# A change to a kernel

A Trainium2 kernel in raw Bass. Each change is traced through the code before it is run; then its result is given, and at the end why.

## The inputs

From the reference program:

~~~python
kernel_name = 'mk_gnn_preln_d4_gnn_r8_c96fd2'
~~~

The reference program's inputs, by name, type and shape:

~~~text
x: float32 [12500, 96]
src: int32 [200000]
dst: int32 [200000]
edge_attr_96: float32 [200000, 96]
L0_gnn_W0: float32 [2, 96, 96]
L0_gnn_b0: float32 [2, 96]
L0_gnn_W1: float32 [2, 96, 96]
L0_gnn_b1: float32 [2, 96]
L0_gnn_W2: float32 [2, 192, 96]
L0_gnn_b2: float32 [2, 96]
L1_gnn_W: float32 [96, 96]
L1_gnn_b: float32 [96]
L2_gnn_W1: float32 [96, 96]
L2_gnn_b1: float32 [96]
L2_gnn_W2: float32 [96, 96]
L2_gnn_b2: float32 [96]
L2_gnn_W3: float32 [96, 96]
L2_gnn_b3: float32 [96]
L3_gnn_Wm1: float32 [192, 96]
L3_gnn_bm1: float32 [96]
L3_gnn_Wm2: float32 [96, 96]
L3_gnn_bm2: float32 [96]
L3_gnn_Wu1: float32 [192, 96]
L3_gnn_bu1: float32 [96]
L3_gnn_Wu2: float32 [96, 96]
L3_gnn_bu2: float32 [96]
~~~

## The kernel

This version passes the check below. Parts that the changes do not touch are left out, as marked.

~~~python
from contextlib import ExitStack
import concourse.bass as bass
from concourse import mybir
F32 = mybir.dt.float32
I32 = mybir.dt.int32
I16 = mybir.dt.int16
F16 = mybir.dt.float16
BF16 = mybir.dt.bfloat16
FP8 = mybir.dt.float8e4
U8 = mybir.dt.uint8
ALU = mybir.AluOpType
ACT = mybir.ActivationFunctionType
AX = mybir.AxisListType.X
N, D = 12500, 96
E = 200000
NT = 98
NPAD = NT * 128
P = 128
TPG = 8
GE = P * TPG
GROUPS = -(-E // GE)
LAST = E - GE
MASKED = (GROUPS * GE - E) // TPG
TAIL = (GROUPS - 1) * GE
TAIL_TILES, TAIL_ROWS = -(-(E - TAIL) // P), (E - TAIL) % P
SHORT = 16 * (TPG - TAIL_TILES)
TAIL_WHOLE = TAIL + (E - TAIL) // P * P
WIN = 128
# ... lines 29 to 35 stand in the diff
TURNS, SLOTS, SIDE = 11, 8, 5
AC = 7
ACW = NT // AC * WIN
LOADS = ((0, 4), (4, 3))
LOADED = [m for m, n in LOADS]
FAR = -1.0e6
# ... lines 42 to 45 left out
WINDOWS = DB * WPB
# ... lines 47 to 58 left out
SETUP_FD = 8
SETUP_ROWS = SETUP_FD + 7
SETUP_T = SETUP_ROWS + 2 + BATCHES + 2
SETUP_EXTRA = SETUP_T + 3 + 18 + 4
SETUP_ROWI = SETUP_EXTRA + 2 + 6
SETUP_TURNED = SETUP_ROWI + 1
# ... lines 65 to 75 stand in the diff
TURN_BATCH_AT = {32 * c - 20 + (FIRST_GROUP_QUAD - 32 * c + 22) % 5 + 5 * n: (c, n) for c in range(1, BATCHES) for n in range(2)}
LEAD = 5
PW, PQ = 3 * D + 2, 3 * D
TURN_AT = 3
HALVES, UNITS = 2, 2 * TURNS
UNIT_AT = 4
# ... lines 82 to 88 stand in the diff
       "clr": (0, 1, 1, 0, 0, 0, 1), "xc": (1, 1, 2, 1, 0, 0, 1), "sq": (1, 1, 2, 1, 0, 0, 1),
       "var": (1, 1, 2, 1, 0, 0, 1), "sd": (1, 1, 2, 1, 0, 0, 1), "read": (0, 1, 1, 1, 1, 1, 1),
       "chain": (3, 3, 7, 5, 1, 1, 6), "h": (1,) * 7, "hi": (1,) * 6 + (0,), "r1": (1,) * 6 + (0,),
       "mid": (1,) * 6 + (0,), "lo": (1,) * 6 + (0,), "tab": (1,) * 7, "par": (0, 1, 1, 1, 1, 1, 0),
       "tr": (0, 0, 0, 1, 1, 1, 1), "ev": (0, 0, 0, 1, 1, 1, 1), "pq": (0,) * 6 + (1,), "pqc": (0,) * 6 + (1,),
       "xl": (0, 0, 1, 1, 0, 0, 1), "res": (0, 0, 1, 1, 0, 0, 1), "ht": (0,) * 6 + (1,), "q": (0,) * 6 + (1,)}
def build(nc, t, out):
    ctx = ExitStack()
    with ctx:
# ... lines 98 to 109 left out
        newparts = [nc.dram_tensor(f"newparts{k}", (P, NT * PQ), BF16, kind="Internal").ap() for k in range(2)]
        part_rows = [parts.rearrange("p (j q) -> (p j) q", q=PQ) for parts in newparts]
        t2 = nc.dram_tensor("t2", (T2_ROWS, 2 * P), I32, kind="Internal").ap()
        dpad = nc.dram_tensor("dpad", (1, 3 * P), I32, kind="Internal").ap()
        amat = nc.dram_tensor("amat", (DB * P * NT * WIN, 1), U8, kind="Internal").ap()
        amat_rows = amat.rearrange("(r n) a -> r (n a)", n=NT * WIN)
        AGG = sb("AGG", [D + 1, N + WIN])
        PARTS = sb("PARTS", [P, NT * PW], BF16)
        SRC = sb("SRC", [P, (GROUPS + 1) * TPG], I32)
        REL = sb("REL", [P, (GROUPS + 1) * TPG])
        GF = sb("GF", [P, PLACE * TPG * (D + 1)])
        G = GF[:, :].rearrange("p (k i f) -> p k i f", k=PLACE, i=TPG)
# ... lines 122 to 134 left out
        GP = [place.bitcast(BF16).rearrange("p (i q) -> p i q", i=TPG) for place in (
# ... lines 136 to 139 left out
        AB = [work[:, 2048 + k * ACW // 4:2048 + (k + 1) * ACW // 4].bitcast(U8) for k in range(AC)]
        AB_BYTES = work[:, 2048:2048 + AC * ACW // 4].bitcast(U8)
        DSB = [work[:, 11400 + k * (D + 1):11400 + (k + 1) * (D + 1)] for k in range(3)]
        BLK = [work[:, k:k + (NT + 1) * WIN // 4].bitcast(FP8) for k in (2048, 8232)]
        OH = [work[:, k * TPG * WIN:(k + 1) * TPG * WIN].rearrange("p (i w) -> p i w", i=TPG) for k in range(2)]
        OHB = [work[:, k * TPG * WIN // 2:(k + 1) * TPG * WIN // 2].bitcast(BF16).rearrange("p (i w) -> p i w", i=TPG)
# ... lines 146 to 166 left out
        ident = sb("ident", [P, P])
# ... lines 168 to 190 left out
        RB = sb("RB", [P, 2 * P], I32)
        LOWS = work[:, 5216:5216 + P].bitcast(I32)
# ... lines 193 to 205 left out
        FREE = [KEYC, ADDR, MULT]
# ... lines 207 to 209 left out
        WSB = [FREE[1][:, 3 * P + (3 + k) * D:3 * P + (4 + k) * D] for k in range(2)]
# ... lines 211 to 224 left out
        PS = ctx.enter_context(nc.psum_tensor("PS", [P, 8, 512], F32))
# ... lines 226 to 235 left out
        S = {name: sem(f"n_{name}") for name in PER}
        R = {name: sem(f"r_{name}") for name in PER if PER[name][1]}
# ... lines 238 to 243 left out
        p_ld = [sem(f"p_ld{m}") for m in range(AC)]
# ... lines 245 to 262 left out
        e_rows = [sem(f"e_rows{k}") for k in range(PLACE)]
        f_oh, f_sum, f_acc = (sem(n) for n in ("f_oh", "f_sum", "f_acc"))
        f_cp, f_turn = sem("f_cp"), sem("f_turn")
        s_src = sem("s_src")
        f_rows = [sem(f"f_rows{k}") for k in range(PLACE)]
# ... lines 268 to 275 left out
        d_turn = sem("d_turn")
        d_add = sem("d_add")
        x_rows = [sem("x_rows0"), sem("x_rows1")]
        x_idx, x_sub, x_oh, x_sum, x_acc = (
            sem(n) for n in ("x_idx", "x_sub", "x_oh", "x_sum", "x_acc"))
        x_ld, x_turn, x_oht, x_pre, x_rel, x_out, x_msg = (
            sem(n) for n in ("x_ld", "x_turn", "x_oht", "x_pre", "x_rel", "x_out", "x_msg"))
        TURN_B, PRE_B, OUT_B = (4, 3), ((5, 6), (2, 3)), (1, 7)
# ... lines 284 to 294 stand in the diff
        NONE = "the tables are built on the chip from destinations in range"
        def at(s, name, phase):
            return 0 if s is R else UNITS * sum(PER[name][:phase])
        def prev(s, name, phase, v):
            return v * PER[name][phase] + (at(s, name, phase) + 1)
        def this(s, name, phase, v, n=0):
            return v * PER[name][phase] + (at(s, name, phase) + n + 2)
        def done(s, name, phase):
            return at(s, name, phase) + UNITS * PER[name][phase] + 1
# ... lines 304 to 307 left out
        def tiles(half, u):
            if half == 0:
                return u * 5, 5, u * 2
            return u * 4 + SPLIT, 3 if isinstance(u, int) and u == TURNS - 1 else 4, u * 2 + 1
        def block_nodes(d):
            return (d + SPLIT if d < HEAD else d - HEAD) * WIN
        def place_of(g):
            return (g + SKIP) % PLACE
        def landed(g, passes=0):
            whole = (g + SKIP) // PLACE + (place_of(g) >= SKIP)
            every = -(-(GG + SKIP - place_of(g)) // PLACE) - (place_of(g) < SKIP)
            return (passes * every + whole) * 16 * TPG
        def rows_dram(ap, t0, n):
            return ap[bass.ds(t0 * P, n * P), :].rearrange("(j p) f -> p j f", p=P)
        def fours(f):
            return 4 if not isinstance(f, int) or f < FOURS else NT % 4
        def u3(ap, n):
            return ap[:, 0:n * D].rearrange("p (j f) -> p j f", f=D)
        def apart(phase, half, u):
            return phase > 0 and half == 1 and isinstance(u, int) and u == TURNS - 1
        def beside_last(half, u):
            return half == 1 and isinstance(u, int) and u == TURNS - 2
        def stat(s, name, phase, half, u, part):
            if isinstance(u, int) and u == TURNS - 1 and PER[name][phase] == 2:
# ... lines 332 to 343 left out
        def prod_of(bank, n):
            return PS[:, bank, 0:n * D].rearrange("p (j f) -> p j f", f=D)
        def turned_at(banks_of, j):
            return PS[0:D, banks_of[1], j * P:(j + 1) * P] if j < 4 else PS[0:D, banks_of[0], 0:P]
        def parts_of(phase, half, u):
            t0, n, _ = tiles(half, u)
            rows = (PARTS[:, bass.ds(t0 * PW, n * PW)].rearrange("p (j q) -> p j q", q=PW) if phase == 0 else
                    buffers(phase, half, u)[4][:, 0:n * PQ].rearrange("p (j q) -> p j q", q=PQ))
# ... lines 352 to 360 left out
        def _(sp):
# ... lines 362 to 366 left out
            first = (GROUPS - 1) * GE
# ... lines 368 to 403 left out
            for name, dst in (("dst", REL[:, :].bitcast(I32)), ("src", SRC[:, :])):
# ... lines 405 to 416 left out
                sp.dma_start(tail[:, TAIL_TILES:TPG],
                             t[name][0:P * (TPG - TAIL_TILES)].rearrange("(p i) -> p i", p=P)).then_inc(s_edges, 16)
            def load_pieces(d, b0, m, n):
                sp.wait_ge(d_mm, d * AC + (b0 * AC + m + n))
# ... lines 421 to 430 left out
            def new_parts(a):
                with sp.If(fast > 0):
                    for k in range(2):
                        sp.wait_ge(a_st[k], 16 * ((DB + 1 - k) // 2))
                    sp.wait_ge(S["par"], prev16(S, "par", a, UNITS - 3))
                    for m in range(AC):
                        sp.wait_ge(d_mm, a * DB * AC + m + 1)
# ... lines 438 to 461 left out
            with sp.If(fast > 0):
                sp.wait_ge(f_acc, 2 + GG)
                sp.wait_ge(d_add, 1 + DB)
# ... lines 465 to 468 left out
            sp.dma_start(degs, AGG[D:D + 1, 0:NPAD]).then_inc(s_deg, 16)
# ... lines 470 to 483 left out
            def table_window(g, k, reused=True):
# ... lines 485 to 487 left out
                sp.dma_start(QW[:, k, :], qtable[bass.ds(base, WIN), :]).then_inc(e_q[k], 16)
            def edge_loads(g, row, k):
                sp.wait_ge(e_sum, g + 1)
                if isinstance(g, int) and g == GROUPS - 1:
                    whole, rest = t["edge_attr_96"][TAIL:TAIL_WHOLE, :], t["edge_attr_96"][TAIL_WHOLE:E, :]
                    sp.dma_start(ATTR[k % 2][:, 0:(TAIL_TILES - 1) * D].rearrange("p (i f) -> p i f", f=D),
                                 whole.rearrange("(i p) f -> p i f", p=P)).then_inc(e_attr[k % 2], 16)
# ... lines 495 to 509 left out
            def turned_rows(f):
                n = fours(f)
                sp.dma_start(HT[:, 0:n * P], hturned[:, bass.ds(f * (4 * P), n * P)]).then_inc(z_ht, 16)
                sp.dma_start(XF[:, 0:n * D], xres[:, bass.ds(f * (4 * D), n * D)]).then_inc(z_xl, 16)
# ... lines 514 to 552 left out
            with sp.Else():
                edge_network(False)
                with sp.If(n_extra > 0):
                    sp.wait_ge(e_acc, 2 + GROUPS)
                    with sp.Fori(0, EXTRA) as j:
# ... lines 558 to 561 left out
                        sp.dma_start(QW[:, 0, :], qtable[bass.ds(base, WIN), :]).then_inc(x_ld, 16)
# ... lines 563 to 572 left out
        def _(pool):
# ... lines 574 to 577 left out
            pool.memset(ident[:, :], 0.0).then_inc(s_const, 1)
# ... lines 579 to 599 left out
            def gather(a, k, i, landed):
                pool.indirect_dma_start(G[:, k, i, 0:D], None, table_rows[a % 2],
                                        bass.IndirectOffsetOnAxis(ap=IDX[:, k, i:i + 1], axis=0)).then_inc(landed, 16)
# ... lines 603 to 611 left out
            def gather_tile(a, k, tile, i, landed):
                pool.indirect_dma_start(G[:, k, i, 0:D], None, table_rows[a % 2],
                                        bass.IndirectOffsetOnAxis(ap=SRC[:, tile:tile + 1], axis=0)).then_inc(landed, 16)
            def rows_of(a, g, i):
                if i == 0 and a * GG + g > 1:
                    pool.wait_ge(f_sum, a * GG + g - 1)
                if a == 0:
                    gather_tile(a, place_of(g), (DG + g) * TPG + i, i, f_rows[place_of(g)])
                else:
                    tile = (DG + g) * TPG + i
                    pool.indirect_dma_start(GP[place_of(g)][:, i, :], None, part_rows[a % 2],
                                            bass.IndirectOffsetOnAxis(ap=SRC[:, tile:tile + 1], axis=0)
                                            ).then_inc(f_rows[place_of(g)], 16)
            def tiles_of(g, groups):
# ... lines 626 to 641 left out
            def aggregation(a):
# ... lines 643 to 645 left out
                with pool.If(fast > 0):
                    if a == 1:
                        for k in range(2):
                            pool.wait_ge(a_st[k], 16 * ((DB + 1 - k) // 2))
# ... lines 650 to 658 left out
            def edge_network():
                pool.wait_ge(S["tab"], 16 * done(S, "tab", 6))
                pool.nop(nofuse=True)
                for g in range(GROUPS):
                    if g >= PLACE:
                        pool.wait_ge(e_pre, 2 * (g - PLACE + 1))
# ... lines 665 to 676 left out
        def _(act):
# ... lines 678 to 696 left out
            act.sem_inc(S["ev"], 1)
# ... lines 698 to 703 left out
            def copy_turned_parts(s, phase, half, u):
                t0, n, v = tiles(half, u)
                hts, at_banks = buffers(phase, half, u)[3], banks(phase, half, u)
# ... lines 707 to 712 left out
                last.then_inc(s["hts"], 1)
# ... lines 714 to 738 left out
            def store_rows(s, phase, half, u):
# ... lines 740 to 745 left out
                act.dma_start(tables[phase % 2][:, bass.ds(t0 * D, n * D)], h[:, 0:n * D]).then_inc(s["tab"], 16)
                if PHASES[phase] == "l2c":
                    act.dma_start(rows_dram(qtable, t0, n), u3(qb, n)).then_inc(s["q"], 16)
                if PHASES[phase] in ("l0b", "l1", "l2c"):
                    act.dma_start(xres[:, bass.ds(t0 * D, n * D)], xl[:, 0:n * D]).then_inc(s["res"], 16)
# ... lines 751 to 771 left out
            def evict(phase, half, u):
                t0, n, v = tiles(half, u)
                hts, at_banks = buffers(phase, half, u)[3], banks(phase, half, u)
# ... lines 775 to 787 left out
                last.then_inc(S["ev"], 1)
                if PHASES[phase] == "l2c":
                    act.wait_ge(S["ev"], this(S, "ev", phase, v))
                    act.dma_start(hturned[:, bass.ds(t0 * P, n * P)], hts[0:D, 0:n * P]).then_inc(S["ht"], 16)
            def load_x(phase, half, u, first=False):
# ... lines 793 to 799 left out
                if PHASES[phase] != "l0b":
                    act.dma_start(xl[:, 0:n * D], xres[:, bass.ds(t0 * D, n * D)]).then_inc(loaded, 16)
# ... lines 802 to 817 left out
            def step(s, phase, q, half, u):
                name = PHASES[phase]
                if name in ("l0a", "l0b") and q == 0:
                    copy_turned_parts(s, phase, half, u)
                if q == 0:
                    stage(s, phase, half, u)
                    clear(s, phase, half, u)
                if name in ("l0a", "l0b", "l1", "l2c") and q == 1:
                    square(s, phase, half, u)
                    root(s, phase, half, u)
                if name == "l0b" and q == 2:
                    square(s, phase, half, u, 1)
                    root(s, phase, half, u, 1)
                if name != "l2c" and q == (2 if name == "l0b" else 1):
                    store_rows(s, phase, half, u)
                    first_part(s, phase, half, u)
                if name != "l2c" and q == (3 if name == "l0b" else 2):
                    second_part(s, phase, half, u)
                if name in ("l1", "l2a", "l2b") and q == 2 or name == "l2c" and q == 1:
                    evict(phase, half, u)
                if name != "l2c" and q == (2 if name == "l0a" else 3):
                    store_parts(s, phase, half, u)
                if name == "l2c" and q == 3:
                    store_rows(s, phase, half, u)
                if q == 3:
                    next_x(phase, half, u)
# ... lines 844 to 898 left out
            def place_quad(q):
# ... lines 900 to 904 left out
                if q % QUADS == 0 and b >= 2:
                    act.wait_ge(d_mm, AC * b)
                    act.wait_ge(a_st[b % 2], 16 * (b // 2))
                    act.wait_ge(b_chk, 2 * b - 3)
                blocks = BLK[(b + 1) % 2].rearrange("p (j k) -> p j k", k=WIN)
                for w in range(4 * q, 4 * q + 4):
                    at_col = w % WPB * WN
                    act.wait_ge(b_mm, w + 1)
                    act.activation(blocks[:, :, at_col:at_col + WN],
                                   PS[:, BUILD_B[w % 3], 0:MW + WN].rearrange("p (j k) -> p j k", k=WN), ACT.Copy,
                                   saturate=False).then_inc(b_ev, 1)
            def first_pass():
                at_r = {0: (0, stage_clear), 1: (0, copy_turned_parts), 4: (0, square), 6: (0, root),
                        8: (0, rows_and_first), 10: (0, second_part), 12: (0, store_parts)}
                for q in range(DB * QUADS):
                    place_quad(q + QUADS)
                    i, r = divmod(q - FIRST_QUAD, SIDE * QUADS)
                    if i <= 0:
                        continue
                    for half, r0 in enumerate((6, 22)):
                        if r == r0 and half == 0:
                            act.wait_ge(d_add, 1 + HEAD + SIDE * i)
                        if r == r0 and half == 1:
                            act.wait_ge(f_acc, 2 + SLOTS * i + UNIT_AT - SKIP)
                        if r - r0 in at_r:
                            at_r[r - r0][1](S, 1, half, i - 1)
                act.wait_ge(d_add, 1 + DB)
                act.wait_ge(f_acc, 2 + GG)
# ... lines 933 to 939 left out
                first_part(s, phase, half, u)
            def nodes(s, phase):
                with act.Fori(0, TURNS - 1) as u:
                    for half in range(HALVES):
                        unit(s, phase, half, u)
# ... lines 945 to 967 stand in the diff
            def degrees():
                act.wait_ge(s_dv, DEGREES)
                act.activation(DINV[:, :], DEG[:, :], ACT.Sqrt).then_inc(s_rt, 1)
            def index(g, k, when, used, done, first=0):
                act.wait_ge(used, when)
                act.nop(nofuse=True)
                act.activation(IDX[:, k, :], SRC[:, bass.ds(g * TPG + first * TPG, TPG)], ACT.Copy).then_inc(done, 1)
            def indices(a):
                with act.Fori(0, GROUPS // 2) as i:
# ... lines 977 to 988 left out
            def edge_network(units):
                def group(g, k):
                    act.wait_ge(e_out, g * 2 + 2)
                    if isinstance(g, int) and g == GROUPS - 1:
                        relu(g * 2, k % 2, e_pre, e_rel, 1, TAIL_TILES * P)
# ... lines 994 to 1011 left out
            def extras(a):
                with act.If(n_extra > 0):
# ... lines 1014 to 1017 left out
                    with act.Fori(0, EXTRA) as j:
# ... lines 1019 to 1021 left out
                        act.activation(IDX[:, 0, :], SRC[:, bass.ds(g * TPG, TPG)], ACT.Copy).then_inc(x_idx, 1)
# ... lines 1023 to 1035 left out
            with act.If(fast == 0):
                act.wait_ge(f_sum, 2 + GG)
# ... lines 1038 to 1045 left out
            for a in range(1, 6):
                if a == 1:
                    for k in range(2):
                        act.wait_ge(a_st[k], 16 * ((DB + 1 - k) // 2))
# ... lines 1050 to 1073 left out
        def _(dve):
# ... lines 1075 to 1198 left out
            def edge_lists():
                dve.wait_ge(s_edges, 16 * 12)
                link(dve.tensor_copy(REL[:, :], REL[:, :].bitcast(I32)))
                every = REL[:, 0:GROUPS * TPG].rearrange("p (g i) -> p g i", i=TPG)
# ... lines 1203 to 1209 left out
            def then(s, phase, v, n, ins):
                n[0] += 1
                if phase and isinstance(v, int) and v == UNITS - 1:
                    own, first = (r_last, 0) if s is R else (n_last, sum(PER["chain"][1:phase]))
                    ins.then_inc(own, 1)
                    dve.wait_ge(own, first + n[0])
                    return
                first = 0 if s is R else at(s, "chain", phase) - sum(PER["chain"][1:phase])
                ins.then_inc(s["chain"], 1)
                dve.wait_ge(s["chain"], v * PER["chain"][phase] + (first + n[0]))
            def centred(s, phase, half, u, n, src):
# ... lines 1221 to 1224 left out
                dve.tensor_tensor(xc, src, per_node(mean, size), ALU.add).then_inc(s["xc"], 1)
            def variance(s, phase, half, u, part=0):
# ... lines 1227 to 1229 left out
                dve.reduce_sum(cols[1][:, 0:size], u3(sq, size), AX).then_inc(s["var"], 1)
# ... lines 1231 to 1248 left out
            def begin(s, phase, half, u, n, part=0):
# ... lines 1250 to 1254 left out
                if part == 0:
# ... lines 1256 to 1260 left out
                    dve.tensor_tensor(xc, prod, per_node(scale[:, bass.ds(t0, size)], size), ALU.mult
                                      ).then_inc(s["read"], 1)
                    dve.wait_ge(s["read"], this(s, "read", phase, v))
# ... lines 1264 to 1272 left out
            def finish(s, phase, half, u, n, part=0):
# ... lines 1274 to 1281 left out
                if name == "l0a":
# ... lines 1283 to 1285 left out
                    dve.sem_inc(s["read"], 1)
                    return
                if name == "l0b" and part == 0:
                    dve.tensor_tensor(xc, prod, per_node(inv, size), ALU.mult).then_inc(s["read"], 1)
                    dve.wait_ge(s["read"], this(s, "read", phase, v))
# ... lines 1291 to 1347 left out
            def step(s, phase, q, after, half, u):
                name = PHASES[phase]
                if name == "l0b":
                    if after and q in (1, 2):
                        chain(s, phase, half, u, q - 1)
                elif q == 1 and after == (name != "l2c"):
                    chain(s, phase, half, u)
                if not after:
                    return
                if name == "l2c":
                    if q == 3:
                        halves(half, u)
                    return
                if q == (3 if name == "l0b" else 2):
                    rest(s, phase, half, u)
                if q == (2 if name == "l0a" else 3):
                    third_part(s, phase, half, u)
# ... lines 1365 to 1368 left out
            def nodes(s, phase):
# ... lines 1370 to 1428 left out
            def prepare(c):
                to, low, whole, left = RB[:, 0:P], LOWS, RB[:, P:2 * P], [0]
# ... lines 1431 to 1442 left out
                to, low, whole = (ap.bitcast(F32) for ap in (to, low, whole))
# ... lines 1444 to 1449 left out
                dve.tensor_tensor(low, low, to, ALU.add).then_inc(b_prep, 1)
# ... lines 1451 to 1454 left out
            def make_quad(q):
# ... lines 1456 to 1464 left out
                slots = SLOT16[c % 2][:, 4 * q % P:4 * q % P + 4]
# ... lines 1466 to 1472 left out
            def accumulate(rows, base, sums):
                window = AGG[0:rows, bass.ds(base, WIN)]
                return dve.tensor_tensor(window, window, sums, ALU.add)
            def messages(k, v, outs, done, first=0):
                for b in range(2):
                    dve.wait_ge(outs, v + (b + 1 + first))
# ... lines 1479 to 1482 left out
            def ready(a):
                if a in (1, 2, 6):
                    dve.wait_ge(S["clr"], done(S, "clr", a))
                elif a:
                    dve.wait_ge(S["ev"], done(S, "ev", a))
            def make(g, k, when, used, done, first=0, places=PLACES, tiles_of=OH):
                dve.wait_ge(used, when)
                one_hot(tiles_of[k], REL[:, bass.ds(g * TPG + first * TPG, TPG)], places).then_inc(done, 1)
            def add(g, k, v, sums, accs, rows, net=False, first=0, dense=None):
                base = load(dve, ET.DVE, BASE_I[0:1, bass.ds(g + first, 1)], N - 1)
                dve.wait_ge(sums, v + 3)
                dve.wait_ge(accs, v + 2)
                if dense is not None:
                    dve.wait_ge(d_add, dense)
                accumulate(rows, base, EWIN if net else PS[0:rows, k, 0:WIN]).then_inc(accs, 1)
            def extras(a, rows, net=False):
                with dve.If(n_extra > 0):
                    with dve.Fori(0, EXTRA) as j:
                        v = j + (a * EXTRA + 1)
                        g = load(dve, ET.DVE, XI[0:1, bass.ds(j, 1)], GROUPS)
                        base = load(dve, ET.DVE, XI[0:1, bass.ds(j + P, 1)], N - 1)
                        dve.wait_ge(x_acc, v)
                        dve.tensor_scalar(XREL[:, :], REL[:, bass.ds(g * TPG, TPG)], SHIFT[:, bass.ds(j, 1)], None,
# ... lines 1506 to 1508 left out
                        if net:
                            dve.wait_ge(x_ld, j * 32 + 32)
                            messages(0, j * 2, x_out, x_msg)
                        dve.wait_ge(x_sum, v)
                        accumulate(rows, base, EWIN if net else PS[0:rows, 0, 0:WIN]).then_inc(x_acc, 1)
# ... lines 1514 to 1578 stand in the diff
                rows, added = D + 1, {"blocks": 0, "groups": 0}
                chains = {}
                def sum_parts(d):
                    tile = DSB[d % 3]
                    dve.wait_ge(d_mm, (d + 2) * AC)
                    dve.tensor_reduce(tile[:, 0:D], PS[:, 2 + d % 2, 0:3 * D].rearrange("p (m f) -> p f m", m=3), AX,
                                      ALU.add)
                    dve.tensor_copy(tile[:, D:D + 1], PS[:, 2 + d % 2, 3 * D:3 * D + 1]).then_inc(d_cp, 1)
                def add_block(d):
                    block_cols = AGG[0:rows, block_nodes(d):block_nodes(d) + WIN]
                    dve.wait_ge(d_turn, d + 1)
                    dve.wait_ge(f_acc, added["groups"] + 2)
                    dve.wait_ge(d_add, d + 1)
                    dve.tensor_tensor(block_cols, block_cols, PS[0:rows, 2 + d % 2, 3 * P:4 * P], ALU.add
                                      ).then_inc(d_add, 1)
                    added["blocks"] += 1
                def add_group(g):
                    add(g, 0, g, f_sum, f_acc, rows, first=DG, dense=added["blocks"] + 1)
                    added["groups"] += 1
                def make_group(g):
                    if g < GG:
                        make(g, g % 2, g + 1, f_sum, f_oh, first=DG, places=IOF[:, 0:WIN])
                def counts(b):
# ... lines 1602 to 1605 left out
                    dve.reduce_max(CM[:, b:b + 1], COUNT, AX).then_inc(b_chk, 1)
# ... lines 1607 to 1649 left out
            def can_be_fast():
                dve.wait_ge(b_chk, 2 * DB)
# ... lines 1652 to 1662 left out
            def degrees():
                dve.wait_ge(s_deg, 32)
                steps[0] = COUNTED + 5
                link(dve.tensor_scalar(RDEG[:, :], DEG[:, :], 1.0, None, ALU.max))
                link(dve.reciprocal(RDEG[:, :], RDEG[:, :]))
                link(dve.tensor_scalar(DEG[:, :], DEG[:, :], 1.0, None, ALU.add))
                assert steps[0] == DEGREES
                dve.wait_ge(s_rt, 1)
                link(dve.reciprocal(DINV[:, :], DINV[:, :]))
            def all_groups(a, rows):
                g0 = a * GROUPS
# ... lines 1674 to 1744 left out
            def last_rows(f):
# ... lines 1746 to 1749 left out
                dve.tensor_tensor(u3(HF, n), u3(XF, n), PS[:, 4, 0:n * D].rearrange("p (j f) -> p j f", f=D),
                                  ALU.add).then_inc(z_h, 1)
# ... lines 1752 to 1755 left out
            with dve.If(fast == 0):
                dve.wait_ge(f_sum, 2 + GG)
# ... lines 1758 to 1760 left out
                dve.memset(AGG[:, :], 0.0).then_inc(a_clear, 1)
# ... lines 1762 to 1781 left out
        def _(pe):
# ... lines 1783 to 1810 left out
            def unsplit(s, phase, half, u):
                t0, n, v = tiles(half, u)
                width = PW if phase == 1 else PQ
                pe.wait_ge(s["hts"], before(s, "hts", phase, half, u))
                pe.wait_ge(s["read"], before(s, "read", phase, half, u))
# ... lines 1816 to 1821 left out
            def product(s, phase, half, u):
                name = PHASES[phase]
                t0, n, v = tiles(half, u)
                hts, ags = (buffers(phase, half, u)[k] for k in (3, 7))
                sums = lambda j, rows: ags[0:rows, j * P:(j + 1) * P]
                if name in ("l0a", "l0b"):
                    pe.wait_ge(s["hts"], this(s, "hts", phase, v))
                else:
                    pe.wait_ge(s["read"], before(s, "read", phase, half, u))
                    pe.wait_ge(S["ev"], before(S, "ev", phase, half, u))
# ... lines 1832 to 1845 left out
            def turned(phase, half, u):
# ... lines 1847 to 1849 left out
                pe.wait_ge(S["read"], this(S, "read", phase, v))
# ... lines 1851 to 1853 left out
            def halves(half, u):
                t0, n, v = tiles(half, u)
                hts = buffers(6, half, u)[3]
                pe.wait_ge(S["ev"], this(S, "ev", 6, v))
# ... lines 1858 to 1875 left out
            def step(s, phase, q, after, half, u):
                name = PHASES[phase]
                if q == 0 and not after and name in ("l0a", "l0b"):
                    unsplit(s, phase, half, u)
                if q == 0 and after:
                    product(s, phase, half, u)
                if after and (q == 2 and name in ("l1", "l2a", "l2b") or q == 1 and name == "l2c"):
                    turned(phase, half, u)
                if after and q == 2 and name == "l2c":
                    halves(half, u)
# ... lines 1886 to 1889 left out
            def nodes(s, phase):
# ... lines 1891 to 1905 left out
            def first_layer(k, q, done, tiles_in=TPG):
                for b in range(-(-tiles_in // 4)):
                    bank, n = PRE_B[k][b], min(tiles_in - 4 * b, 4)
                    pe.matmul(PS[0:D, bank, 0:n * P], QW[:, q, :], OHT[k][:, b * HE:b * HE + n * P], start=True, stop=False)
                    for i in range(n):
                        last = pe.matmul(PS[0:D, bank, i * P:(i + 1) * P], G[:, q, 4 * b + i, 0:D], ident[:, :],
                                         start=False, stop=(i == n - 1))
                    last.then_inc(done, 1)
            def edge_out(v, rel, done, tiles_in=TPG):
                for b in range(-(-tiles_in // 4)):
                    pe.wait_ge(rel, v + (b + 1))
                    for i in range(4 * b, min(4 * b + 4, tiles_in)):
# ... lines 1918 to 1920 left out
            def message_sums(k, v, msg, done, tiles_in=TPG):
                for i in range(tiles_in):
                    if i % 4 == 0:
                        pe.wait_ge(msg, v + (i // 4 + 1))
                    last = pe.matmul(EWIN, MSG[:, i, :], OH[k][:, i, :], start=(i == 0), stop=(i == tiles_in - 1))
                last.then_inc(done, 1)
            def group(k, v, landed, rows_sem, oh, sums, accs, rows):
                pe.wait_ge(oh, v + 1)
                pe.wait_ge(rows_sem, landed)
                pe.wait_ge(accs, v + 1)
                window_sums(k, rows, sums)
            def all_groups(a, rows):
                with pe.Fori(0, GROUPS // 2) as i:
# ... lines 1934 to 1936 left out
                with pe.If(n_extra > 0):
                    pe.wait_ge(a_acc, 2 + (a + 1) * GROUPS)
                    with pe.Fori(0, EXTRA) as j:
                        pe.wait_ge(x_oh, j + (a * EXTRA + 1))
                        pe.wait_ge(x_rows[a // 4], j * (16 * TPG) + (a % 4 * EXTRA + 1) * 16 * TPG)
                        window_sums(0, rows, x_sum)
# ... lines 1943 to 2016 stand in the diff
                def build_window(w):
                    if w % 4 == 0:
                        pe.wait_ge(b_oh, w // 4 + 1)
                    if w >= 3:
                        pe.wait_ge(b_ev, w - 2)
# ... lines 2022 to 2024 left out
                def turn_batch(c, n, groups=0):
# ... lines 2026 to 2028 left out
                    pe.wait_ge(f_acc, groups + 2)
                    turned["batches"] += 1
                    values = LOWS if n == 0 else RB[:, P:2 * P]
                    pe.transpose(TURNED_B, values.bitcast(F32), ident[:, :]).then_inc(b_tr, 1)
                def gathered(g):
                    pe.wait_ge(f_oh, g + 1)
                    pe.wait_ge(f_rows[place_of(g)], landed(g) - (SHORT if g == GG - 1 else 0))
                    pe.wait_ge(f_acc, g + 2)
                    pe.wait_ge(b_bt, turned["batches"])
                    n = TPG if g < GG - 1 else TAIL_TILES
                    for i in range(n):
                        last = pe.matmul(PS[0:D + 1, 0, 0:WIN], G[:, place_of(g), i, 0:D + 1], OH[g % 2][:, i, :],
                                         start=(i == 0), stop=(i == n - 1))
                    last.then_inc(f_sum, 1)
                def turn_sums(d):
                    pe.wait_ge(d_cp, d + 1)
                    pe.transpose(PS[0:D + 1, 2 + d % 2, 3 * P:4 * P], DSB[d % 3], ident[:, :]).then_inc(d_turn, 1)
                def beside(q):
                    d, k = divmod(q, QUADS)
                    if k == 3 and d:
                        turn_sums(d - 1)
                    at_group, late = divmod(q - FIRST_GROUP_QUAD, 5)
# ... lines 2051 to 2066 left out
                for d in range(DB):
                    pe.wait_ge(b_ev, WPB * (d + 1))
                    if d >= 2:
                        pe.wait_ge(d_add, d)
# ... lines 2071 to 2083 left out
                pe.transpose(PS[0:1, 7, 0:P], col[:, 5:6], ident[:, :]).then_inc(s_pe, 1)
                turn_sums(DB - 1)
                pe.wait_ge(d_add, 1 + DB)
                pe.wait_ge(s_ones, 1)
                last_units(S, 1)
            def edge_network(units):
                def hidden_layer(g, k, quad):
                    pe.wait_ge(e_oht, g + 1)
                    pe.wait_ge(e_q[k % 4], quad * 16 + (k // 4 + 1) * 16)
                    short = SHORT if isinstance(g, int) and g == GROUPS - 1 else 0
                    pe.wait_ge(e_rows[k % 4], quad * (16 * TPG) + ((k // 4 + 1) * 16 * TPG - short))
                    first_layer(k % 2, k % 4, e_pre, tiles_of(g))
                def tiles_of(g):
# ... lines 2097 to 2197 left out
~~~

## The check

Each version is built for the chip and then run in the instruction-level simulator with its race detector on. The run must end, and the outputs must be finite and agree with the reference within bounds. A version can fail by a data race, a semaphore race, a deadlock, NaN or inf, wrong values, a read of memory that it has not written, or a refusal by the build. The simulator fills memory that was never written with NaN and refuses most reads of bytes that still belong to an earlier tile.

## Change 1, to the kernel above

~~~diff
--- before.py
+++ after.py
@@ -29,7 +29,7 @@
 EXTRA = (N - 1) // WIN
 SPLIT = 55
 DB = 57
-DG = 112
+DG = 113
 HEAD, SKIP = DB - SPLIT, DG - 108
 GG = GROUPS - DG
 DT = DG * TPG
@@ -65,11 +65,11 @@
 SETUP_DONE = SETUP_TURNED + 6 + 3 + 3 + 2 + 4 + 4 + 2 + 6
 COUNTED = SETUP_DONE + 4
 DEGREES = COUNTED + 5 + 3
-SHARE = [range(SIDE * AC * k // SLOTS, SIDE * AC * (k + 1) // SLOTS) for k in range(SLOTS)]
-LAST_AT = (0, 6, 12, 17, 22, 27, 31, 34, 35)
-LAST_SHARE = [range(LAST_AT[k], LAST_AT[k + 1]) for k in range(SLOTS)]
-FIRST_AT = {(1, 3): (0, 3, 6, 9, 13, 20, 27, 35, 42), (2, 4): (0, 3, 6, 9, 11, 18, 25, 33, 49)}[HEAD, SKIP]
-FIRST_SHARE = [range(FIRST_AT[k], FIRST_AT[k + 1]) for k in range(SLOTS)]
+PIECES_FIRST, PIECES_TENTHS = 10, 48
+def pieces_before(t):
+    if t <= SKIP:
+        return 0
+    return min(DB * AC, PIECES_FIRST + (t - 1 - SKIP) * PIECES_TENTHS // 10)
 PLACE = 4
 FIRST_QUAD = HEAD * QUADS
 FIRST_GROUP_QUAD = FIRST_QUAD + 5 * SKIP
@@ -82,7 +82,19 @@
 LATE = 3
 FOURS = NT // 4
 UT = 5
-SLOT_OF = (0, UNIT_AT)
+def unit_slots():
+    slots, free = {}, 0
+    for u in range(TURNS - 1):
+        done = (HEAD + SIDE * (u + 1)) * AC + TURN_AT + 1
+        first = max(free, next(t for t in range(TURNS * SLOTS) if pieces_before(t + 1) >= done))
+        second = max(first + 4, (u + 1) * SLOTS + UNIT_AT)
+        slots[0, u], slots[1, u] = first, second
+        free = second + 3
+    return slots
+UNIT_SLOTS = unit_slots()
+def units_in(t):
+    return [(half, u, t - UNIT_SLOTS[half, u]) for u in range(TURNS - 1) for half in range(HALVES)
+            if 0 <= t - UNIT_SLOTS[half, u] < 4]
 PHASES = ("in", "l0a", "l0b", "l1", "l2a", "l2b", "l2c")
 PRODUCT_AFTER = {"l0b": 1, "l1": 1, "l2a": 1, "l2b": 1, "l2c": 0}
 PER = {"uns": (0, 1, 1, 0, 0, 0, 0), "ags": (0, 1, 1, 1, 1, 1, 1), "hts": (0, 1, 1, 0, 0, 0, 0), "out": (0, 1, 1, 1, 1, 1, 1),
@@ -284,11 +296,10 @@
         EWIN = PS[0:D, OUT_B[0], 4 * D:4 * D + WIN]
         PLACES = PS[:, 7, 4 * D:4 * D + WIN]
         TURNED_B = PS[:, 0, 3 * P:4 * P]
-        DENSE_B, DENSE_T = (2, 3, 2, 3, 5), (0, 1, 0, 1, 2)
-        def dense_at(b, start):
-            if not start:
-                return b % SIDE
-            return SIDE - 1 if b == SIDE + HEAD - 1 else b % 2
+        def dense_bank(a, d):
+            return 2 + (a * DB + d) % 2
+        def dense_tile(a, d):
+            return DSB[(a * DB + d) % 2]
         EPLACES = PS[:, 0, 0:WIN]
         ESTART = PS[:, 0, WIN:WIN + GROUPS]
         HE = GE // 2
@@ -945,23 +956,15 @@
                 last_x(phase)
                 last_units(s, phase)
             def beside(a):
-                def turn(i, start=False):
-                    for s in range(SLOTS):
-                        for half in range(HALVES):
-                            q = s - SLOT_OF[half]
-                            if start or not 0 <= q < 4:
-                                continue
-                            if q == 0 and half == 0:
-                                act.wait_ge(d_add, i * SIDE + (a * DB + HEAD + 1))
-                            if q == 0 and half == 1:
-                                act.wait_ge(f_acc, i * SLOTS + (a * GG + UNIT_AT - SKIP + 2))
-                            step(S, a + 1, q, half, i - 1)
-                turn(0, start=True)
                 if a == 1:
                     degrees()
-                with act.Fori(1, TURNS - 1) as i:
-                    turn(i)
-                turn(TURNS - 1)
+                for t in range(TURNS * SLOTS):
+                    for half, u, q in units_in(t):
+                        if q == 0 and half == 0:
+                            act.wait_ge(d_add, a * DB + HEAD + SIDE * (u + 1) + 1)
+                        if q == 0 and half == 1:
+                            act.wait_ge(f_acc, a * GG + SLOTS * (u + 1) + UNIT_AT - SKIP + 2)
+                        step(S, a + 1, q, half, u)
                 act.wait_ge(d_add, 1 + (a + 1) * DB)
                 act.wait_ge(f_acc, 2 + (a + 1) * GG)
                 last_units(S, a + 1, True)
@@ -1514,65 +1517,56 @@
                     dve.wait_ge(x_acc, (a + 1) * EXTRA + 1)
             def beside(a):
                 g0, b0 = a * GG, a * DB
-                def sum_parts(d, b):
-                    bank, tile = DENSE_B[b], DSB[DENSE_T[b]]
+                def sum_parts(d):
+                    bank, tile = dense_bank(a, d), dense_tile(a, d)
                     dve.wait_ge(d_mm, d * AC + (b0 + 2) * AC)
                     dve.tensor_reduce(tile[:, 0:D], PS[:, bank, 0:3 * D].rearrange("p (m f) -> p f m", m=3), AX,
                                       ALU.add).then_inc(d_cp, 1)
-                def add_block(d, b, nodes, windows):
-                    block_cols = AGG[0:D, bass.ds(nodes, WIN)]
+                def add_block(d, windows):
+                    block_cols = AGG[0:D, block_nodes(d):block_nodes(d) + WIN]
                     dve.wait_ge(d_turn, d + (b0 + 1))
                     dve.wait_ge(f_acc, windows + (g0 + 2))
                     dve.wait_ge(d_add, d + (b0 + 1))
-                    dve.tensor_tensor(block_cols, block_cols, PS[0:D, DENSE_B[b], 3 * P:4 * P], ALU.add).then_inc(d_add, 1)
-                def window(i, s, more):
-                    g = i * SLOTS + (s - SKIP)
+                    dve.tensor_tensor(block_cols, block_cols, PS[0:D, dense_bank(a, d), 3 * P:4 * P], ALU.add
+                                      ).then_inc(d_add, 1)
+                def window(t):
+                    g = t - SKIP
                     dve.wait_ge(f_sum, g + (g0 + 3))
-                    dve.tensor_reduce(WSB[s % 2], PS[:, s % 2, 0:3 * D].rearrange("p (m f) -> p f m", m=3), AX,
+                    dve.tensor_reduce(WSB[t % 2], PS[:, t % 2, 0:3 * D].rearrange("p (m f) -> p f m", m=3), AX,
                                       ALU.add).then_inc(f_cp, 1)
-                    if more:
-                        make(g + 2, s % 2, g + (g0 + 3), f_sum, f_oh, first=DG, tiles_of=OHB)
+                    if g + 2 < GG:
+                        make(g + 2, t % 2, g + (g0 + 3), f_sum, f_oh, first=DG, tiles_of=OHB)
                 def add_window(g, k, blocks):
                     base = load(dve, ET.DVE, BASE_I[0:1, bass.ds(g + DG, 1)], N - 1)
                     dve.wait_ge(f_turn, g + (g0 - GG + 1))
                     dve.wait_ge(f_acc, g + (g0 + 2))
                     dve.wait_ge(d_add, blocks + (b0 + 1))
                     accumulate(D, base, PS[0:D, k, 3 * P:4 * P]).then_inc(f_acc, 1)
-                def turn(i, start=False, last=False):
-                    added = i * SIDE + (HEAD - 1) if not start else 0
-                    share = FIRST_SHARE if start else LAST_SHARE if last else SHARE
-                    for s in range(SLOTS):
-                        more = not (last and s > SLOTS - 3)
-                        if not (start and s <= SKIP):
-                            add_window(i * SLOTS + (s - 1 - SKIP), (s - 1) % 2, added)
-                        for half in range(HALVES):
-                            if not start and 0 <= s - SLOT_OF[half] < 4:
-                                step(S, a + 1, s - SLOT_OF[half], False, half, i - 1)
-                        for q in share[s]:
-                            b, m = divmod(q, AC)
-                            d = b if start else i * SIDE + (b + HEAD)
-                            if m == TURN_AT and not (start and b == 0):
-                                nodes = block_nodes(d - 1) if start else (i * SIDE + (b - 1)) * WIN
-                                windows = max(0, s - SKIP) if start else i * SLOTS + (s - SKIP)
-                                add_block(d - 1, dense_at(b - 1, start), nodes, windows)
-                                added = added + 1
-                            if m == AC - 1:
-                                sum_parts(d, dense_at(b, start))
-                        if not (start and s < SKIP):
-                            window(i, s, more)
-                        for half in range(HALVES):
-                            if not start and 0 <= s - SLOT_OF[half] < 4:
-                                step(S, a + 1, s - SLOT_OF[half], True, half, i - 1)
+                def slot(t):
+                    pieces = range(pieces_before(t), pieces_before(t + 1))
+                    blocks = max(0, (pieces_before(t) - TURN_AT - 1) // AC)
+                    if t > SKIP:
+                        add_window(t - 1 - SKIP, (t - 1) % 2, blocks)
+                    for half, u, q in units_in(t):
+                        step(S, a + 1, q, False, half, u)
+                    for piece in pieces:
+                        d, m = divmod(piece, AC)
+                        if m == TURN_AT and d:
+                            add_block(d - 1, max(0, t - SKIP))
+                        if m == AC - 1:
+                            sum_parts(d)
+                    if t >= SKIP:
+                        window(t)
+                    for half, u, q in units_in(t):
+                        step(S, a + 1, q, True, half, u)
                 for k in range(2):
                     make(k, (k + SKIP) % 2, g0 + 2, f_sum, f_oh, first=DG, tiles_of=OHB)
                 ready(a)
-                turn(0, start=True)
-                if a == 1:
-                    degrees()
-                with dve.Fori(1, TURNS - 1) as i:
-                    turn(i)
-                turn(TURNS - 1, last=True)
-                add_block(DB - 1, SIDE - 1, block_nodes(DB - 1), GG - 1)
+                for t in range(TURNS * SLOTS):
+                    if a == 1 and t == SLOTS:
+                        degrees()
+                    slot(t)
+                add_block(DB - 1, GG - 1)
                 add_window(GG - 1, (SLOTS - 1) % 2, DB)
                 last_units(S, a + 1)
             def first_pass():
@@ -1943,74 +1937,72 @@
             def with_dense(a):
                 g0, b0 = a * GG, a * DB
                 piece_tiles = NT // AC
-                def gathered(i, s, last_turn):
-                    v = i * SLOTS + (g0 + s - SKIP)
-                    pe.wait_ge(f_oh, v + 1)
-                    short = 0 if s % PLACE != PLACE - 1 else SHORT * (a + (last_turn and s == SLOTS - 1))
-                    pe.wait_ge(f_rows[s % PLACE], i * (SLOTS // PLACE * 16 * TPG) + (landed(s - SKIP, a) - short))
-                    pe.wait_ge(f_acc, v + 1)
-                    tiles_in = TAIL_TILES if last_turn and s == SLOTS - 1 else TPG
+                def gathered(t):
+                    g = t - SKIP
+                    pe.wait_ge(f_oh, g0 + g + 1)
+                    short = 0 if t % PLACE != PLACE - 1 else SHORT * (a + (g == GG - 1))
+                    pe.wait_ge(f_rows[t % PLACE], landed(g, a) - short)
+                    pe.wait_ge(f_acc, g0 + g + 1)
+                    tiles_in = TAIL_TILES if g == GG - 1 else TPG
                     for n in range(tiles_in):
-                        last = pe.matmul(PS[:, s % 2, 0:PQ], OHB[s % 2][:, n, :], GP[s % PLACE][:, n, :],
+                        last = pe.matmul(PS[:, t % 2, 0:PQ], OHB[t % 2][:, n, :], GP[t % PLACE][:, n, :],
                                          start=(n == 0), stop=(n == tiles_in - 1))
                     last.then_inc(f_sum, 1)
-                def turn_window(i, s):
-                    pe.wait_ge(f_cp, i * SLOTS + (g0 - GG + s - SKIP + 1))
-                    pe.transpose(PS[0:D, s % 2, 3 * P:4 * P], WSB[s % 2], ident[:, :]).then_inc(f_turn, 1)
-                def piece(d, b, m):
+                def turn_window(t):
+                    pe.wait_ge(f_cp, g0 - GG + t - SKIP + 1)
+                    pe.transpose(PS[0:D, t % 2, 3 * P:4 * P], WSB[t % 2], ident[:, :]).then_inc(f_turn, 1)
+                def piece(d, m):
                     if m in LOADED:
                         pe.wait_ge(d_ld[m], d * 16 + (b0 - DB + 1) * 16)
                     if m == 0:
                         pe.wait_ge(d_add, d + b0)
-                    if isinstance(d, int) and d == 0:
+                    if d == 0:
                         pe.wait_ge(p_ld[m], 16 * a)
                     pe.nop(nofuse=True)
                     for jj in range(piece_tiles):
                         j = m * piece_tiles + jj
-                        last = pe.matmul(PS[:, DENSE_B[b], 0:PQ], AB[m][:, jj * WIN:(jj + 1) * WIN].bitcast(FP8),
+                        last = pe.matmul(PS[:, dense_bank(a, d), 0:PQ], AB[m][:, jj * WIN:(jj + 1) * WIN].bitcast(FP8),
                                          PARTS[:, j * PQ:j * PQ + PQ], start=(j == 0), stop=(j == NT - 1))
                     last.then_inc(d_mm, 1)
-                def turn_sums(d, b):
+                def turn_sums(d):
                     pe.wait_ge(d_cp, d + (b0 + 1))
-                    pe.transpose(PS[0:D, DENSE_B[b], 3 * P:4 * P], DSB[DENSE_T[b]][:, 0:D], ident[:, :]).then_inc(d_turn, 1)
-                def turn(i, start=False, last_turn=False):
-                    share = FIRST_SHARE if start else LAST_SHARE if last_turn else SHARE
-                    for s in range(SLOTS):
-                        for half in range(HALVES):
-                            if not start and s == SLOT_OF[half]:
-                                step(S, a + 1, 0, False, half, i - 1)
-                        for q in share[s]:
-                            b, m = divmod(q, AC)
-                            d = b if start else i * SIDE + (b + HEAD)
-                            if m == TURN_AT and not (start and b == 0):
-                                turn_sums(d - 1, dense_at(b - 1, start))
-                            if start and q == AC:
-                                pe.wait_ge(S["read"], done(S, "read", a))
-                                name = "hts" if a < 3 else "ev"
-                                pe.wait_ge(S[name], done(S, name, a))
-                            piece(d, dense_at(b, start), m)
-                            if q == share[s][0] and not (start and s <= SKIP):
-                                if s:
-                                    turn_window(i, s - 1)
-                                else:
-                                    turn_window(i - 1, SLOTS - 1)
-                            if q == share[s][0] + PRODUCT_AFTER[PHASES[a + 1]] and not start:
-                                for half in range(HALVES):
-                                    if s == SLOT_OF[half] + 1:
-                                        step(S, a + 1, 0, True, half, i - 1)
-                        if not (start and s < SKIP):
-                            gathered(i, s, last_turn)
-                        for half in range(HALVES):
-                            q = s - SLOT_OF[half]
-                            if start or not 1 <= q < 4:
-                                continue
-                            step(S, a + 1, q, True, half, i - 1)
-                turn(0, start=True)
-                with pe.Fori(1, TURNS - 1) as i:
-                    turn(i)
-                turn(TURNS - 1, last_turn=True)
-                turn_sums(DB - 1, SIDE - 1)
-                turn_window(TURNS - 1, SLOTS - 1)
+                    pe.transpose(PS[0:D, dense_bank(a, d), 3 * P:4 * P], dense_tile(a, d)[:, 0:D], ident[:, :]
+                                 ).then_inc(d_turn, 1)
+                def slot(t):
+                    for half, u, q in units_in(t):
+                        if q == 0:
+                            step(S, a + 1, 0, False, half, u)
+                    first, end = pieces_before(t), pieces_before(t + 1)
+                    for p in range(first, end):
+                        d, m = divmod(p, AC)
+                        if m == TURN_AT and d:
+                            turn_sums(d - 1)
+                        if p == AC:
+                            pe.wait_ge(S["read"], done(S, "read", a))
+                            name = "hts" if a < 3 else "ev"
+                            pe.wait_ge(S[name], done(S, name, a))
+                        piece(d, m)
+                        if p == first and t > SKIP:
+                            turn_window(t - 1)
+                        if p == min(first + PRODUCT_AFTER[PHASES[a + 1]], end - 1):
+                            products(t)
+                    if first == end:
+                        if t > SKIP:
+                            turn_window(t - 1)
+                        products(t)
+                    if t >= SKIP:
+                        gathered(t)
+                    for half, u, q in units_in(t):
+                        if q > 0:
+                            step(S, a + 1, q, True, half, u)
+                def products(t):
+                    for half, u, q in units_in(t):
+                        if q == 1:
+                            step(S, a + 1, 0, True, half, u)
+                for t in range(TURNS * SLOTS):
+                    slot(t)
+                turn_sums(DB - 1)
+                turn_window(TURNS * SLOTS - 1)
                 pe.wait_ge(d_add, 1 + b0 + DB)
                 last_units(S, a + 1)
             def first_pass():
~~~

### Trace

1. The diff, hunk by hunk.
- `DG` 112 to 113. `SKIP = DG - 108`, `GG = GROUPS - DG`, `DT`, `FIRST_GROUP_QUAD`, `place_of` and `landed` all follow from it.
- The `SHARE` tables become `pieces_before(t)`, over dense pieces.
- `SLOT_OF` becomes `UNIT_SLOTS` and `units_in(t)`, the slots of the node units.
- `DENSE_B`/`DENSE_T`/`dense_at` become `dense_bank` (PSUM banks 2 and 3) and `dense_tile` (`DSB[0]`, `DSB[1]`).
- Scalar `beside`: the loop is unrolled over 88 slots; waits on `d_add` and `f_acc`.
- Vector `beside`: unrolled; uses `d_mm`, `d_cp`, `d_turn`, `d_add`, `f_sum`, `f_cp`, `f_turn`, `f_acc`, `f_oh`.
- Tensor `with_dense`: unrolled; the same semaphores plus `f_rows`, `d_ld`, `p_ld`.

2. Constants. `GROUPS` = ceil(200000/1024) = 196. Before: `DG` = 112, `GG` = 84, `SKIP` = 4. After: `GG` = 83, `SKIP` = 5. `HEAD` = 57 - 55 = 2 in both. The slot count `TURNS * SLOTS` = 88 equals `GG + SKIP` in both, so the last slot t = 87 carries g = 82 = `GG - 1`. The tail group has 320 edges, so `TAIL_TILES` = 3 and `SHORT` = 80.

3. Piece schedule. `pieces_before(5)` = 0, `pieces_before(6)` = 10, `pieces_before(15)` = 10 + 43 = 53, `pieces_before(87)` = 10 + 388 = 398, and `pieces_before(88)` = min(399, 403) = 399 = 57*7. Every piece is issued once and the final slot holds one piece. The schedule covers the dense work.

4. Unit schedule. For u = 0, done = 7*7 + 4 = 53, so the first half starts at slot 14 and the second at max(18, 12) = 18. For u = 1, done = 88, giving slots 22 and 26. For u = 9, done = 368, giving slots 80 and 84; the last step is at 87, inside the range. The Scalar wait for u = 0, `a * DB + HEAD + SIDE * (u + 1) + 1`, needs blocks 0 to 6. `add_block(6)` is at piece 52, which is before `pieces_before(15)`. This count agrees.

5. Dense banks and tiles. Does piece 0 of block d overwrite bank `2 + (a*DB+d)%2` before block d-2 was added? It waits `pe.wait_ge(d_add, d + b0)`. `d_add` has base 1, so the value d + b0 means blocks up to d-2 are added in this pass. Across passes, `a*DB + d` is continuous in the alternation. For the `DSB` tile, `sum_parts(d)` waits for `d_mm` of block d's last piece, and `turn_sums(d-2)` stands before block d's pieces in the Tensor queue. The Trainium skill says matmuls start and complete in program order, so that read is over. Both reuses close.

6. Row places under the new `SKIP`. `PLACE = 4` is unchanged, and `place_of(g) = (g + SKIP) % PLACE`. With `SKIP` = 5 the groups g = 0, 1, 2, 3, 4 go to places 1, 2, 3, 0, 1. Consecutive use of four places still holds. The question is whether `landed` counts the gathers into each place.

7. The printed line is `whole = (g + SKIP) // PLACE + (place_of(g) >= SKIP)`, returned times `16 * TPG` = 128.
- With `SKIP` = 4: g = 0 gives 4//4 = 1, g = 3 gives 7//4 = 1, g = 4 gives 2. Each equals the number of gathers into that place.
- With `SKIP` = 5: g = 0 (place 1) gives 5//4 = 1; g = 1 (place 2) gives 6//4 = 1; g = 2 (place 3) gives 7//4 = 1. These are right.
- g = 3 (place 0) gives 8//4 + (0 >= 5) = 2, hence 256. But slots 0 and 4 had no group, so g = 3 is the first gather into place 0 and only 128 are posted for it.
The formula discounts one unused slot per place, while place 0 now has two of them. No hunk touches `landed`.

8. Does a later gather supply the missing 128? In the first pass, `rows_of` does `gather_tile(a, place_of(g), (DG + g) * TPG + i, i, f_rows[place_of(g)])`, eight DMAs of 16 each. The next group in place 0 is g = 7. Its first tile is held by `pool.wait_ge(f_sum, a * GG + g - 1)`, which is `f_sum >= 6`.

The base of `f_sum` comes from the consumers: `add` waits `v + 3` for group v, and the end waits `2 + GG`, so the base is 2 and `f_sum` is 3 after group 0. The value 6 therefore needs groups 0 to 3 summed. The Tensor side of group 3, in first-pass `gathered`, is `pe.wait_ge(f_rows[place_of(g)], landed(g) - ...)`, that is `f_rows[0] >= 256`, before its matmuls and `last.then_inc(f_sum, 1)`.

So group 3 waits for gather 7, and gather 7 waits for group 3.

9. Could `f_rows[0]` start at a nonzero value? In the unmodified kernel, place 0 gets g = 0 and the wait is 128, equal to its own eight gathers. A base of 128 would let that wait pass before any row had landed, so base zero is what the printed count implies. The lines of `tiles_of` and of Pool's `aggregation` are left out; the hold on `f_sum` sits inside `rows_of` at `i == 0` whatever order they use, and the later tiles of group 7 would follow it on Pool's queue.

10. Is the stall reached? The first pass gathers from table 0 and runs before any `beside(a)`. Groups 0 to 2 have correct counts: f_rows 1, 2 and 3 need 128 each, and gathers g = 0 to 4 are let through with `f_sum` at 2 and 3. The Tensor queue then blocks at group 3. The Vector engine waits at `f_sum >= 6` in `add_group(3)`, and the other engines stop behind `d_mm`, `b_mm` or `f_acc`. Nothing posts to `f_rows[0]` again.

11. Remaining places. In `with_dense`, `landed(g, a)` also uses `every` = ceil((GG + SKIP - p)/4) - (p < SKIP). For place 0 that is 22 - 1 = 21, while slots 8 to 84 give 20 gathers, so the later passes are overcounted too. They are never reached. `short` subtracts multiples of 80, and only for place 3, where t = 87 falls, which agrees. The new operands in banks 2 and 3 are the same kinds of PSUM and SBUF operand as before, so no build refusal appears in printed lines.

12. Weighing. The rewritten schedule of pieces, units and dense banks closes where it was traced. The fault is in untouched `landed`, once `SKIP` exceeds `PLACE`: the wait of group 3 asks for 256 while only 128 can arrive before it. It does not depend on timing and comes in the first pass, ahead of all the new `beside` code. The wait is too high rather than too low, so no early read or race comes first. The forecast is a hang with the Tensor engine waiting on `f_rows[0]`.

Verdict before the run: it deadlocks (chance of passing: 4 in 100).

### Result

The version deadlocked.

~~~text
DeadlockException: Deadlock detected!
simulate(): machine quiescent with 13 timeline(s) still parked — deadlock:
  Core 0: PL waits for PE, PE waits for PL.
  The program has branches, so an instruction said to be still to come may never run.
  Core 0: PL is stuck at I-1999 (RegisterMove, just before kernel.py:624): f_sum (Sem209) is 5 and must be >= 6. PE I-51154 (Matmult, kernel.py:2032) would add 1, but comes 8 instructions after I-51146, where PE is stuck; 494 more instructions would add to it.
  Core 0: PE is stuck at I-51146 (EventSemaphore, just before kernel.py:2032): f_rows0 (Sem214) is 128 and must be >= 256. PL I-2000 (DMACopy, kernel.py:624) would add 16, but comes
~~~

## Trying a fix

Steps 7 and 8 found it: PE's `f_rows0` 128/256 is `landed(3)`; PL's `f_sum` 5/6 is gather 7. The text breaks off after "but comes". Step 11's 21-for-20 `every` needs the same mending. Separately, odd passes now start block 0 in bank 3, before the `p == AC` waits.

~~~diff
--- before.py
+++ after.py
@@ -326,6 +326,6 @@
             return (g + SKIP) % PLACE
         def landed(g, passes=0):
-            whole = (g + SKIP) // PLACE + (place_of(g) >= SKIP)
-            every = -(-(GG + SKIP - place_of(g)) // PLACE) - (place_of(g) < SKIP)
+            whole = g // PLACE + 1
+            every = -(-(GG - g % PLACE) // PLACE)
             return (passes * every + whole) * 16 * TPG
         def rows_dram(ap, t0, n):
@@ -1978,5 +1978,5 @@
                         if m == TURN_AT and d:
                             turn_sums(d - 1)
-                        if p == AC:
+                        if p == 0:
                             pe.wait_ge(S["read"], done(S, "read", a))
                             name = "hts" if a < 3 else "ev"
~~~

Group 3 now waits 128, and `every` is 20 for place 0 and 21 elsewhere. Moving the waits to piece 0 restores the old order for bank 3, which the last units likely still read; those units precede this pass on every engine, so no cycle appears. The remaining risk is the later passes, never reached before: unit overlap at slot 80, and places reused across passes, likely ordered by the table stores. Chance of passing: 66 in 100.

The patched version passed the check.

The pass confirms the new count: group 3 now waits for what its own gathers post, and the new `every` holds in later passes. That cures the deadlock. Moving `p == AC` to `p == 0` rests on left-out bank lines and was not tested alone. It also orders even passes, whose block 0 stays in bank 2, giving up block 0's overlap with the last units; a condition on `dense_bank(a, d)` would be narrower. Not run on a chip.

## Why change 1 failed

A wait for a place must count the gathers that went into it, not the slots that passed over it. The rule comes from `landed` and from `rows_of`, which posts for groups alone. Before the change `SKIP` equalled `PLACE`, so each place had exactly one slot without a group, and the formula left out exactly one.

A chip would hang too (not run): the Trainium skill's page on debugging hangs lists unsatisfiable semaphore waits as a cause.

The trace in hindsight. Steps 7 and 8 decided it and hold. Step 10's "The Vector engine waits at `f_sum >= 6` in `add_group(3)`" and its list for the other engines rest on left-out lines: `make_group(5)` also waits for 6, and the printed message places only PL and PE. Step 9's doubt over the base is settled: the count printed for `f_rows0` is that of group 3's own eight gathers, so it began at zero. Step 11's overcount for place 0 recounts correctly, and the patched version mends it. Step 5's "Both reuses close" looks at dense blocks alone; whether the last units of the previous phase still use bank 3 depends on left-out lines, and the pass does not settle it.

To carry over. When a change moves a constant that shifts a round-robin of buffers, recompute every semaphore count derived from it for the first use of each buffer and for the total carried into later passes, in untouched helpers too; here `landed` held only while `SKIP` did not exceed `PLACE`.
